# A change to a kernel

A Trainium2 kernel in Tile. Each change is traced through the code before it is run; then its result is given, and at the end why.

## The reference

~~~python
import numpy as np
import jax
import jax.numpy as jnp
def _softmax(x, axis=-1):
    return jax.nn.softmax(x, axis=axis)
def _gelu(x):
    return jax.nn.gelu(x, approximate=True)
def _silu(x):
    return jax.nn.silu(x)
def _sigmoid(x):
    return jax.nn.sigmoid(x)
def _layernorm(x, axis=-1, eps=1e-5):
    m = jnp.mean(x, axis=axis, keepdims=True)
    v = jnp.var(x, axis=axis, keepdims=True)
    return (x - m) / jnp.sqrt(v + eps)
def _scatter_add(tgt, idx, src, axis=0):
    return tgt.at[idx].add(src)
def _segment_sum(src, seg, n):
    return jax.ops.segment_sum(src, seg, n)
kernel_name = 'mk_conv_preact_d2_conv_nchw48_bc757a'
def setup_inputs(seed: int = 0):
    np.random.seed(seed)
    _w = jnp.asarray
    def _rec_inputs():
        import jax
        import jax.numpy as jnp
        _gk = jax.random.key(seed)
        x = -0.0004039 + 1 * jax.random.normal(jax.random.fold_in(_gk, 1), (32, 48, 64, 128), jnp.float32)
        return x
    x = _rec_inputs()
    def _L0_conv_setup():
        import jax, jax.numpy as jnp
        import numpy as np
        B, C, H, W = (32, 48, 64, 128)
        K = 5
        def _conv1d(x, w, b):
            y = jax.lax.conv_general_dilated(x, w, window_strides=(1,), padding=[(2, 2)], dimension_numbers=('NCH', 'OIH', 'NCH'))
            return y + b[None, :, None]
        key = jax.random.key(seed)
        ks = jax.random.split(key, 7)
        s = 0.02
        return {'x': jax.random.normal(ks[0], (B, C, H, W), dtype=jnp.float32), 'down_w': jax.random.normal(ks[1], (C, C, K), dtype=jnp.float32) * s, 'down_b': jax.random.normal(ks[2], (C,), dtype=jnp.float32) * s, 'right_w': jax.random.normal(ks[3], (C, C, K), dtype=jnp.float32) * s, 'right_b': jax.random.normal(ks[4], (C,), dtype=jnp.float32) * s, 'left_w': jax.random.normal(ks[5], (C, C, K), dtype=jnp.float32) * s, 'left_b': jax.random.normal(ks[6], (C,), dtype=jnp.float32) * s}
    _L0_conv_all = _L0_conv_setup()
    _L0_conv_in = {k: v for k, v in _L0_conv_all.items() if k in ('down_w', 'down_b', 'right_w', 'right_b', 'left_w', 'left_b', )}
    del _L0_conv_all
    def _L1_conv_setup():
        import jax, jax.numpy as jnp
        import numpy as np
        B, C, H, W = (32, 48, 64, 128)
        K = 5
        def _conv1d(x, w, b):
            y = jax.lax.conv_general_dilated(x, w, window_strides=(1,), padding=[(2, 2)], dimension_numbers=('NCH', 'OIH', 'NCH'))
            return y + b[None, :, None]
        key = jax.random.key(seed)
        ks = jax.random.split(key, 7)
        s = 0.02
        return {'x': jax.random.normal(ks[0], (B, C, H, W), dtype=jnp.float32), 'down_w': jax.random.normal(ks[1], (C, C, K), dtype=jnp.float32) * s, 'down_b': jax.random.normal(ks[2], (C,), dtype=jnp.float32) * s, 'right_w': jax.random.normal(ks[3], (C, C, K), dtype=jnp.float32) * s, 'right_b': jax.random.normal(ks[4], (C,), dtype=jnp.float32) * s, 'left_w': jax.random.normal(ks[5], (C, C, K), dtype=jnp.float32) * s, 'left_b': jax.random.normal(ks[6], (C,), dtype=jnp.float32) * s}
    _L1_conv_all = _L1_conv_setup()
    _L1_conv_in = {k: v for k, v in _L1_conv_all.items() if k in ('down_w', 'down_b', 'right_w', 'right_b', 'left_w', 'left_b', )}
    del _L1_conv_all
    return {
        "x": x,
        "L0_conv_down_w": _L0_conv_in["down_w"],
        "L0_conv_down_b": _L0_conv_in["down_b"],
        "L0_conv_right_w": _L0_conv_in["right_w"],
        "L0_conv_right_b": _L0_conv_in["right_b"],
        "L0_conv_left_w": _L0_conv_in["left_w"],
        "L0_conv_left_b": _L0_conv_in["left_b"],
        "L1_conv_down_w": _L1_conv_in["down_w"],
        "L1_conv_down_b": _L1_conv_in["down_b"],
        "L1_conv_right_w": _L1_conv_in["right_w"],
        "L1_conv_right_b": _L1_conv_in["right_b"],
        "L1_conv_left_w": _L1_conv_in["left_w"],
        "L1_conv_left_b": _L1_conv_in["left_b"],
    }
def reference(x, L0_conv_down_w, L0_conv_down_b, L0_conv_right_w, L0_conv_right_b, L0_conv_left_w, L0_conv_left_b, L1_conv_down_w, L1_conv_down_b, L1_conv_right_w, L1_conv_right_b, L1_conv_left_w, L1_conv_left_b):
    import jax
    import jax.numpy as jnp
    def _L0_conv_ref(x, down_w, down_b, right_w, right_b, left_w, left_b):
        import jax, jax.numpy as jnp
        import numpy as np
        B, C, H, W = (32, 48, 64, 128)
        K = 5
        def _conv1d(x, w, b):
            y = jax.lax.conv_general_dilated(x, w, window_strides=(1,), padding=[(2, 2)], dimension_numbers=('NCH', 'OIH', 'NCH'))
            return y + b[None, :, None]
        Bb, Cc, Hh, Ww = x.shape
        def step(w, b):
            def f(carry, inp):
                nxt = inp + _conv1d(carry, w, b)
                return (nxt, nxt)
            return f
        xs = jnp.moveaxis(x, 2, 0)
        d0 = xs[0]
        _, d_rest = jax.lax.scan(step(down_w, down_b), d0, xs[1:])
        D = jnp.concatenate([d0[None], d_rest], 0)
        seq = jnp.concatenate([D[Hh - 3::-1], D[Hh - 1:Hh]], 0)
        u0 = D[Hh - 1]
        _, u_rest = jax.lax.scan(step(down_w, down_b), u0, seq)
        U = jnp.concatenate([u0[None], u_rest], 0)[::-1]
        ws = jnp.moveaxis(jnp.moveaxis(U, 0, 2), 3, 0)
        r0 = ws[0]
        _, r_rest = jax.lax.scan(step(right_w, right_b), r0, ws[1:])
        R = jnp.concatenate([r0[None], r_rest], 0)
        l0 = R[Ww - 1]
        _, l_rest = jax.lax.scan(step(left_w, left_b), l0, R[Ww - 2::-1])
        L = jnp.concatenate([l0[None], l_rest], 0)[::-1]
        return jnp.moveaxis(L, 0, 3)
    def _L1_conv_ref(x, down_w, down_b, right_w, right_b, left_w, left_b):
        import jax, jax.numpy as jnp
        import numpy as np
        B, C, H, W = (32, 48, 64, 128)
        K = 5
        def _conv1d(x, w, b):
            y = jax.lax.conv_general_dilated(x, w, window_strides=(1,), padding=[(2, 2)], dimension_numbers=('NCH', 'OIH', 'NCH'))
            return y + b[None, :, None]
        Bb, Cc, Hh, Ww = x.shape
        def step(w, b):
            def f(carry, inp):
                nxt = inp + _conv1d(carry, w, b)
                return (nxt, nxt)
            return f
        xs = jnp.moveaxis(x, 2, 0)
        d0 = xs[0]
        _, d_rest = jax.lax.scan(step(down_w, down_b), d0, xs[1:])
        D = jnp.concatenate([d0[None], d_rest], 0)
        seq = jnp.concatenate([D[Hh - 3::-1], D[Hh - 1:Hh]], 0)
        u0 = D[Hh - 1]
        _, u_rest = jax.lax.scan(step(down_w, down_b), u0, seq)
        U = jnp.concatenate([u0[None], u_rest], 0)[::-1]
        ws = jnp.moveaxis(jnp.moveaxis(U, 0, 2), 3, 0)
        r0 = ws[0]
        _, r_rest = jax.lax.scan(step(right_w, right_b), r0, ws[1:])
        R = jnp.concatenate([r0[None], r_rest], 0)
        l0 = R[Ww - 1]
        _, l_rest = jax.lax.scan(step(left_w, left_b), l0, R[Ww - 2::-1])
        L = jnp.concatenate([l0[None], l_rest], 0)[::-1]
        return jnp.moveaxis(L, 0, 3)
    def _gn(v, G=16, eps=1e-5):
        B_, C_, H_, W_ = v.shape
        g = v.reshape(B_, G, C_ // G, H_, W_)
        m = jnp.mean(g, axis=(2, 3, 4), keepdims=True)
        s = jnp.var(g, axis=(2, 3, 4), keepdims=True)
        return ((g - m) / jnp.sqrt(s + eps)).reshape(v.shape)
    def _ln_c(v, eps=1e-6):
        m = jnp.mean(v, axis=1, keepdims=True)
        s = jnp.var(v, axis=1, keepdims=True)
        return (v - m) / jnp.sqrt(s + eps)
    def _ln_t(v, eps=1e-5):
        m = jnp.mean(v, axis=-1, keepdims=True)
        s = jnp.var(v, axis=-1, keepdims=True)
        return (v - m) / jnp.sqrt(s + eps)
    def _to_tokens(v):
        B_, C_, H_, W_ = v.shape
        return v.reshape(B_, C_, H_ * W_).transpose(0, 2, 1)
    def _from_tokens(t, like):
        B_, C_, H_, W_ = like.shape
        return t.transpose(0, 2, 1).reshape(B_, C_, H_, W_)
    x = x + _L0_conv_ref(_gn(x), L0_conv_down_w, L0_conv_down_b, L0_conv_right_w, L0_conv_right_b, L0_conv_left_w, L0_conv_left_b)
    x = x + _L1_conv_ref(_gn(x), L1_conv_down_w, L1_conv_down_b, L1_conv_right_w, L1_conv_right_b, L1_conv_left_w, L1_conv_left_b)
    return x
~~~

## The kernel

This version passes the check below. Parts that the changes do not touch are left out, as marked.

~~~python
from contextlib import ExitStack
import concourse.bass as bass
import concourse.tile as tile
from concourse import mybir
from concourse._compat import with_exitstack
F32 = mybir.dt.float32
AF = mybir.ActivationFunctionType
ALU = mybir.AluOpType
C = 48
ODD = 64
P = ODD + C
TAPS = 5
GROUPS = 16
GN_EPS = 1e-5
SIDES = (slice(0, C), slice(ODD, ODD + C))
GB = 8
E8 = 8
FULL = 128
NG = E8 * C // FULL
NQ = 4
LOAD = 16
DOWN, RIGHT, LEFT = range(3)
PIECES = (
# ... lines 24 to 34 left out
PRODUCTS = (
# ... lines 36 to 45 left out
PHASES = (
# ... lines 47 to 60 left out
def kernel_body(
    ctx: ExitStack,
    tc: tile.TileContext,
    x: bass.AP,
    w: bass.AP,
# ... lines 66 to 68 left out
):
    nc = tc.nc
    B, _, H, W = x.shape
    NK = W // E8
    NH = H // E8
    KQ = NK // NQ
    WQ = W // NQ
    N = NK * GB
    RUN = KQ * GB
    LINE = E8 * RUN
    UNIT = NH * LINE
    SLOT = 2 * NG * UNIT
    HALF = H // 2
    NGRP = B // GB
    BN = 512
    NBN = H * W // (2 * BN)
    CHANNEL = H * W * GB
    PAD = 1024
    assert N == FULL and SLOT == NG * HALF * N and SLOT == 6 * UNIT
    cpool = ctx.enter_context(tc.tile_pool(name="cpool", bufs=1))
    stat_pool = ctx.enter_context(tc.tile_pool(name="stat", bufs=1))
    dram = ctx.enter_context(tc.tile_pool(name="dram", bufs=1, space=bass.MemoryType.DRAM))
    ps_step = ctx.enter_context(
        tc.tile_pool(name="ps_step", bufs=1, space=bass.MemoryType.PSUM)
    )
    ps_rows = ctx.enter_context(
        tc.tile_pool(name="ps_rows", bufs=1, space=bass.MemoryType.PSUM)
    )
    ps_stat = ctx.enter_context(
        tc.tile_pool(name="ps_stat", bufs=1, space=bass.MemoryType.PSUM)
    )
    def const(shape, name):
        return cpool.tile(shape, F32, tag=name, name=name)
    arena = const([FULL, 3 * SLOT + 4 * UNIT], "arena")
    slot = [arena[:, i * SLOT : (i + 1) * SLOT] for i in range(3)]
    stage = arena[:, 3 * SLOT :].rearrange("p (i n) -> p i n", i=4)
    wt = {k: const([FULL, NG, NG * FULL], f"w{k}") for k in ("right", "left")}
    downs = const([FULL, 2, NG, NG * FULL], "downs")
    wt |= {f"down{i}": downs[:, i] for i in range(2)}
    bd = const([FULL, NG, 2, 3], "bd")
    mask_sb = const([P, P], "mask_sb")
    maskp = const([P, NG, FULL], "maskp")
    mask_in = const([FULL, NG, P], "mask_in")
    last = const([FULL, NG * N], "last")
    junk = const([FULL, BN], "junk")
    def kept(name):
        return [
            dram.tile([C, CHANNEL + PAD], F32, tag=f"{name}{g}", name=f"{name}{g}")[:, 0:CHANNEL]
            for g in range(NGRP)
        ]
    source = [kept("xin"), kept("mid")]
    ups = [kept("upa"), kept("upb")]
    taps = [
        [dram.tile([C, TAPS, C], F32, tag=f"taps{i}{j}", name=f"taps{i}{j}") for j in range(3)]
        for i in range(2)
    ]
    spill = [
        dram.tile([2 * NG, FULL, UNIT], F32, tag=f"spill{i}", name=f"spill{i}")
        for i in range(4)
    ]
    HELD = (2, 1, 0)
    held = {
        j: dram.tile([C, 2 * CHANNEL // NQ], F32, tag=f"held{j}", name=f"held{j}") for j in HELD
    }
    def by_row(t, e, h0, h1):
        t = t.rearrange("c (i q a e n) -> e a c i q n", i=E8, q=NQ, a=NH, e=E8)[e, h0 // E8]
        return t[:, h0 % E8 : h0 % E8 + h1 - h0].rearrange("c i q n -> c (i q) n")
    def lines(t, h0, h1):
        t = t.rearrange("c (i q a n) -> a c i q n", i=E8, q=NQ, a=NH)[h0 // E8]
        return t[:, h0 % E8 : h0 % E8 + h1 - h0].rearrange("c i q n -> c (i q) n")
    def by_col(t, e, j):
        return t.rearrange("c (i q n) -> i q c n", i=E8, q=NQ)[e, j]
    def dma(dst, src, queue=None):
        (queue or nc.sync).dma_start(dst, src)
    tail = {}
    def in_order(fn, *args):
        traced = nc.cur_bb.bb.instructions
        n = len(traced)
        fn(*args)
        for ins in traced[n:]:
            if ins.engine in tail:
                tc.add_manual_dep(
                    ins,
                    tail[ins.engine].name,
                    mybir.DependencyInfo(
                        mybir.DependencyClass.NoSync, mybir.DependencyReason.DATA
                    ),
                    reason="in_order",
                )
            tail[ins.engine] = ins
    def pieces(o):
        return [(e, c0, c1, p0) for e, c0, c1, g, p0 in PIECES if g == o]
    coeffs = {}
    def slots(k):
        return (0, 1, 2) if k % 2 == 0 else (2, 1, 0)
    def load_weights(key: str, layer: int, way: int, dma=dma):
        t = taps[layer][way]
        for j in range(TAPS):
            d, si = divmod(TAPS - 1 - j, 2)
            dma(t[:, j], w[SIDES[si], layer, way, d, SIDES[0]])
        nc.gpsimd.memset(wt[key], 0.0)
        for e, c0, c1, i, p0 in PIECES:
            to = C * (e - TAPS // 2) - FULL * (i - 1)
            dma(
                wt[key][p0 : p0 + c1 - c0, i, to : to + TAPS * C],
                t[c0:c1].rearrange("c k m -> c (k m)"),
            )
    def load_constants(dma):
        dma(mask_sb, mask)
        for e, c0, c1, o, p0 in PIECES:
            dma(bd[p0 : p0 + c1 - c0, o], bias[c0:c1])
            dma(mask_in[p0 : p0 + c1 - c0, o], mask[c0:c1])
    def spread_masks():
        for e, c0, c1, o, p0 in PIECES:
            nc.gpsimd.tensor_copy(maskp[:, o, p0 : p0 + c1 - c0], mask_sb[:, c0:c1])
        nc.gpsimd.tensor_scalar(mask_in, mask_in, 2.0 / E8, None, ALU.mult)
    def stat_tile(shape, name, key):
        return stat_pool.tile(shape, F32, tag=name, name=f"{name}_{key}")
    def scaling(key, layer, g, averages, masks):
        n = len(masks)
        yield from averages(key)
        mean_p, var_p = averages.result
        def average(ps, rhs):
            for i in range(n):
                nc.tensor.matmul(ps, masks[i], rhs[:, i], start=i == 0, stop=i == n - 1)
        def expand(ps, rhs):
            for o in range(NG):
                nc.tensor.matmul(ps[:, o], maskp[:, o], rhs, start=True, stop=True)
        def small(name):
            return stat_tile([FULL, NG, GB], name, key)
        ps = ps_stat.tile([FULL, 2 * NG + 2, GB], F32, tag="ps_stat", name=f"ps_{key}")
        average(ps[0:P, 0], mean_p)
        yield
        mean_c = stat_tile([P, GB], "mean_c", key)
        nc.vector.tensor_copy(mean_c, ps[0:P, 0])
        yield
        expand(ps[:, 1 : 1 + NG], mean_c)
        yield
        mean = small("mean")
        nc.vector.tensor_copy(mean, ps[:, 1 : 1 + NG])
        at = mean if n > 1 else mean_c.unsqueeze(1)
        np_ = FULL if n > 1 else P
        spare = small("dev")
        dev = spare[0:np_, 0:n]
        nc.vector.tensor_tensor(dev, mean_p, at, ALU.subtract)
        nc.vector.tensor_tensor(dev, dev, dev, ALU.mult)
        nc.vector.tensor_tensor(dev, dev, var_p, ALU.add)
        yield
        average(ps[0:P, 1 + NG], dev)
        yield
        var_c = stat_tile([P, GB], "var_c", key)
        nc.vector.tensor_copy(var_c, ps[0:P, 1 + NG])
        yield
        expand(ps[:, 2 + NG :], var_c)
        yield
        var = small("var")
        nc.vector.tensor_scalar(var, ps[:, 2 + NG :], GN_EPS, None, ALU.add)
        std = small("std")
        nc.scalar.activation(std, var, AF.Sqrt)
        yield
        yield
        r0 = std
        nc.vector.reciprocal(r0, std)
        t0 = spare
        nc.vector.tensor_tensor(t0, var, r0, ALU.mult)
        nc.vector.tensor_tensor(t0, t0, r0, ALU.mult)
        yield
        nc.vector.tensor_scalar(t0, t0, -0.5, 1.5, ALU.mult, ALU.add)
        scale, offset = (
            stat_pool.tile(
                [FULL, NG, GB], F32, tag=f"{t}{layer}{g}", name=f"{t}{layer}{g}"
            )
            for t in ("scale", "offset")
        )
        nc.vector.tensor_tensor(scale, r0, t0, ALU.mult)
        nc.vector.scalar_tensor_tensor(offset, mean, -1.0, scale, ALU.mult, ALU.mult)
        coeffs[layer, g] = scale, offset
    class InputStats:
        def __init__(self, key, nv):
            self.nv = nv
            if nv:
                self.st = stat_tile([P, nv, NBN * 6], "bn", key)
            if nv < GB:
                self.sum, self.neg, self.dev2 = (
                    stat_tile([P, GB, NBN], f"{n}_x", key)[:, nv:] for n in ("sum", "neg", "dev2")
                )
        def take(self, i, nat, b):
            for n in range(nat.shape[-1] // BN):
                at = slice(6 * (i + n), 6 * (i + n + 1))
                nc.vector.bn_stats(self.st[:, b, at], nat[:, b, n * BN : (n + 1) * BN])
# ... lines 259 to 310 left out
        def __init__(self, key):
            self.st = stat_tile([FULL, NG * GB, NQ * 6], "bn", key)
        def take(self, j, g, nat, b):
            view = nat.rearrange("p (n b) -> p b n", b=GB)
            nc.vector.bn_stats(self.st[:, g * GB + b, 6 * j : 6 * (j + 1)], view[:, b])
        def __call__(self, key):
            mv = stat_tile([FULL, NG, GB, 2], "mv_r", key)
            for g in range(NG):
                for b in range(GB):
                    nc.vector.bn_aggr(mv[:, g, b], self.st[:, g * GB + b])
                yield
            self.result = mv[:, :, :, 0], mv[:, :, :, 1]
    class ResultStatsA:
        def __init__(self, key):
            self.sum, self.neg, self.dev2 = (
                stat_tile([FULL, NG * GB, NQ], n, key) for n in ("sum", "neg", "dev2")
            )
# ... lines 328 to 346 left out
        def __call__(self, key):
# ... lines 348 to 353 left out
            nc.vector.tensor_tensor(
                dev, dev, mean.unsqueeze(2).to_broadcast([FULL, NG * GB, NQ]), ALU.add
            )
            nc.vector.tensor_tensor(dev, dev, dev, ALU.mult)
            yield
            nc.vector.scalar_tensor_tensor(
                dev, self.dev2, 1.0 / n, dev, ALU.mult, ALU.add
            )
            var = stat_tile([FULL, NG * GB], "var_r", key)
            nc.vector.tensor_reduce(var, dev, mybir.AxisListType.X, ALU.add)
            nc.vector.tensor_scalar(var, var, 1.0 / NQ, None, ALU.mult)
            yield
            self.result = tuple(t.rearrange("p (g b) -> p g b", g=NG) for t in (mean, var))
    x_masks = [mask_sb]
    r_masks = [mask_in[:, g] for g in range(NG)]
    def take_in(g, h0, nat):
        n = nat.shape[-1] // W
        for s in range(2):
            h = h0 + s * n
            if n < E8:
                dma(
                    nat[SIDES[s]],
                    x[g * GB : (g + 1) * GB, :, h : h + n].rearrange("b c h w -> c b (h w)"),
                )
            else:
                for b in range(GB):
                    take_batch(g, b, h, s, nat)
    def take_batch(g, b, h, s, nat):
        n = nat.shape[-1] // W
        dma(nat[SIDES[s], b], x[g * GB + b, :, h : h + n].rearrange("c h w -> c (h w)"))
    def permute(nat, r0, perm, engines):
        rows = perm.shape[-1] // (W * GB)
        src = nat.rearrange("p b (r q k e) -> p r q e k b", q=NQ, k=KQ, e=E8)
        dst = perm.rearrange("p (r q e k b) -> p r q e k b", r=rows, q=NQ, e=E8, b=GB)
        for i in range(rows * NQ):
            r, q = divmod(i, NQ)
            eng = engines[i * len(engines) // (rows * NQ)]
            copy = eng.copy if eng is nc.scalar else eng.tensor_copy
            copy(dst[:, r, q], src[:, r0 + r, q])
    def put_out(g, h, perm, stride):
        n = perm.shape[-1] // (W * GB)
        for s in range(2):
            dma(
                lines(source[0][g], h + s * stride, h + s * stride + n),
                perm[SIDES[s]].rearrange("p (m n) -> p m n", n=LINE),
            )
    def row_views(k):
        return [slot[i].rearrange("p (o h n) -> p o h n", o=NG, h=HALF) for i in slots(k)]
    def row(k, h):
        return row_views(k)[h // HALF][:, :, h % HALF]
    def move_rows(k, h0, h1, to_dram):
        _, layer, g = PHASES[k]
        view = row_views(k)[h0 // HALF]
        t = (ups if to_dram else source)[layer][g]
        for h in range(h0, h1, E8):
            end = min(h1, h + E8)
            for o in range(NG):
                for e, c0, c1, p0 in pieces(o):
                    here = view[p0 : p0 + c1 - c0, o, h % HALF : h % HALF + end - h]
                    here = here.rearrange("p h (q n) -> p (h q) n", q=NQ)
                    there = by_row(t, e, h, end)[c0:c1]
                    if to_dram:
                        dma(there, here)
                    else:
                        dma(here, there)
    def scale_rows(k, h0, h1):
        _, layer, g = PHASES[k]
        scale, offset = coeffs[layer, g]
        view = row_views(k)[h0 // HALF][:, :, h0 % HALF : h0 % HALF + h1 - h0]
        view = view.rearrange("p o h (k b) -> p o b h k", b=GB)
        for b in range(GB):
            for o in range(NG):
                args = view[:, o, b], scale[:, o, b : b + 1], offset[:, o, b : b + 1]
                nc.scalar.activation(
                    args[0], args[0], AF.Identity, bias=args[2], scale=args[1]
                )
    def scale_at_once(k, h0, h1, eng):
        _, layer, g = PHASES[k]
        view = row_views(k)[h0 // HALF][:, :, h0 % HALF : h0 % HALF + h1 - h0]
        view = view.rearrange("p o h (k b) -> p o (h k) b", b=GB)
        for t, op in zip(coeffs[layer, g], (ALU.mult, ALU.add)):
            t = t.unsqueeze(2).to_broadcast([FULL, NG, (h1 - h0) * NK, GB])
            eng.tensor_tensor(view, view, t, op)
    UNITS = [(g, half) for g in range(NG) for half in range(2)]
    def quarter(k, j):
        return slot[slots(k)[j % 3]].rearrange("p (o s n) -> p s o n", s=2, o=NG)
    def load_unit(k, j, i, a0=0, a1=NH, e0=0, e1=E8, queue=None):
        _, layer, pair = PHASES[k]
        o, half = UNITS[i]
        part = slice(a0 * LINE, a1 * LINE)
        for e, c0, c1, p0 in pieces(o):
            if not e0 <= e < e1:
                continue
            dma(
                quarter(k, j)[p0 : p0 + c1 - c0, half, o, part],
                by_col(ups[layer][2 * pair + half], e, j)[c0:c1, part],
                queue,
            )
    def spill_unit(k, i, back):
        _, layer, pair = PHASES[k]
        o, half = UNITS[i]
        here, there = quarter(k, 0)[:, half, o], spill[2 * layer + pair][i]
        if back:
            dma(here, there)
        else:
            dma(there, here)
    HH = NH // 2
    def load_residual(k, j, i, nat):
        _, layer, pair = PHASES[k]
        if layer == 0:
            o, half = UNITS[i]
            t = source[0][2 * pair + half]
            for e, c0, c1, p0 in pieces(o):
                dma(nat[p0 : p0 + c1 - c0], by_col(t, e, j)[c0:c1])
            return
        o, r = divmod(i, 2)
        view = nat.rearrange("p (s n) -> p s n", s=2)
        part = slice(r * HH * LINE, (r + 1) * HH * LINE)
        for e, c0, c1, p0 in pieces(o):
            for s in range(2):
                dma(
                    view[p0 : p0 + c1 - c0, s],
                    by_col(source[1][2 * pair + s], e, j)[c0:c1, part],
                    nc.scalar,
                )
    def add_residual(k, j, i, nat):
        o, half = UNITS[i]
        unit = quarter(k, j)[:, half, o]
        nc.gpsimd.tensor_tensor(unit, unit, nat, ALU.add)
    def keep_result(k, j, i):
        _, layer, pair = PHASES[k]
        o, half = UNITS[i]
        for e, c0, c1, p0 in pieces(o):
            dma(
                by_col(source[1][2 * pair + half], e, j)[c0:c1],
                quarter(k, j)[p0 : p0 + c1 - c0, half, o],
            )
    def add_permuted(k, j, i, nat, perm, engines):
        o, r = divmod(i, 2)
        res = quarter(k, j)[:, :, o].rearrange(
            "p s (a e k b) -> p a s b k e", a=NH, e=E8, b=GB
        )[:, r * HH : (r + 1) * HH]
        inp = nat.rearrange("p (s a e k b) -> p a s b k e", s=2, a=HH, e=E8, b=GB)
        dst = perm.rearrange("p (a s b k e) -> p a s b k e", a=HH, s=2, b=GB, e=E8)
        for a in range(HH):
            for s in range(2):
                engines[(2 * a + s) % len(engines)].tensor_tensor(
                    dst[:, a, s], res[:, a, s], inp[:, a, s], ALU.add
                )
    def store_result(k, j, i, perm):
        pair = PHASES[k][2]
        o, r = divmod(i, 2)
        both = out[2 * pair * GB : 2 * (pair + 1) * GB]
        dst = both.rearrange("b c (a e) w -> e a c b w", e=E8)[..., j * WQ : (j + 1) * WQ]
        src = perm.rearrange("p (a b n) -> p a b n", a=HH, b=2 * GB)
        for a in range(HH):
            for e, c0, c1, p0 in pieces(o):
                to = nc.sync if a < HH // 2 else nc.scalar
                dma(dst[e, r * HH + a, c0:c1], src[p0 : p0 + c1 - c0, a], to)
    def hold_result(j, i, perm):
        o, r = divmod(i, 2)
        n = 2 * GB * WQ
        dst = held[j].rearrange("c (a e n) -> e c a n", e=E8, n=n)[:, :, r * HH : (r + 1) * HH]
        for e, c0, c1, p0 in pieces(o):
            dma(dst[e, c0:c1], perm[p0 : p0 + c1 - c0].rearrange("p (a n) -> p a n", n=n))
    def let_result(j, b, part):
        src = held[j][part].rearrange("c (h b n) -> b (c h) n", b=2 * GB, n=WQ)
        dst = out[b, part].rearrange("c h w -> (c h) w")
        dma(dst[:, j * WQ : (j + 1) * WQ], src[b])
    def step(key, weights, b_at, src, inp, dst, whole, part):
        ps = [
            ps_step.tile([FULL, N], F32, tag=f"step{o}", name=f"step{o}_{key}")
            for o in range(NG)
        ]
        left = [sum(1 for p in PRODUCTS if p[1] == o) for o in range(NG)]
        seen = [0] * NG
        for i, o, s in PRODUCTS:
            seen[o] += 1
            nc.tensor.matmul(
                part(whole(ps[o]), -s),
                weights[:, i, FULL * (o - NG * s - i + 1) : FULL * (o - NG * s - i + 2)],
                part(src(i), s),
                start=seen[o] == 1,
                stop=seen[o] == left[o],
            )
            if seen[o] == left[o]:
                layer, way = b_at
                nc.vector.scalar_tensor_tensor(
                    dst(o),
                    whole(ps[o]),
                    bd[:, o, layer, way : way + 1],
                    inp(o),
                    ALU.add,
                    ALU.add,
                )
    def row_step(k, h, prev, inp, name):
        _, layer, g = PHASES[k]
        def part(t, s):
            return t[:, max(0, s) * GB : N + min(0, s) * GB]
        step(
            f"{layer}{g}{name}{h}",
            wt[f"down{layer}"],
            (layer, DOWN),
            lambda i: prev[:, i],
            lambda o: inp[:, o],
            lambda o: row(k, h)[:, o],
            lambda ps: ps,
            part,
        )
    def col_step(k, way, v0, v1):
        _, layer, pair = PHASES[k]
        def col(v):
            kb, e = divmod(v, E8)
            j, kk = divmod(kb, KQ)
            view = slot[slots(k)[j % 3]].rearrange(
                "p (o m e k b) -> p o e k m b", o=NG, e=E8, k=KQ, b=GB
            )
            return lambda o: view[:, o, e, kk]
        def part(t, s):
            t = t.rearrange("p (s a) b -> p s a b", s=2)
            return t[:, :, max(0, s) : NH + min(0, s)] if s else t
        step(
            f"{layer}{pair}{'drl'[way]}{v1}",
            wt["right" if way == RIGHT else "left"],
            (layer, way),
            col(v0),
            col(v1),
            col(v1),
            lambda ps: ps.rearrange("p (m b) -> p m b", b=GB),
            part,
        )
    def scans(k):
        if PHASES[k][0] == "rows":
            for h in range(1, H):
                yield lambda h=h: row_step(k, h, row(k, h - 1), row(k, h), "d")
            end = last.rearrange("p (o n) -> p o n", o=NG)
            for h in range(H - 2, -1, -1):
                yield lambda h=h: row_step(
                    k, h, row(k, h + 1), row(k, h - 1) if h else end, "u"
                )
        else:
# ... lines 595 to 599 left out
    def at(t, fn, *args):
        agenda.append((t, len(agenda), fn, args))
    def spread(t, gen, every):
        def go(t):
            if next(gen, "end") != "end":
                at(t + every, go, t + every)
                agenda.sort(key=lambda a: a[:2])
        at(t, go, t)
    def plan_input(g, times, work, lag, nats, perms):
        stats = InputStats(f"x{g}", GB // 2 if g == 1 else 0)
        rows = nats[0].shape[-1] // W
        ahead, pieces_of = len(nats), rows * W // BN
        per = rows * W * GB // perms[0].shape[-1]
        for j, t in enumerate(times):
            nat = nats[j % ahead]
            if j == 0 and g > 1:
                at(t - 7, take_in, g, 0, nat)
            for i in range(per):
                perm, r = perms[i % len(perms)], i * rows // per
                at(t + i * work / per, permute, nat, r, perm, [nc.gpsimd])
                at(t + i * work / per + 4, put_out, g, 2 * rows * j + r, perm, rows)
            for b in range(stats.nv):
                at(t + lag + 1.25 * b, stats.take, pieces_of * j, nat, b)
            at(t + lag, stats.take_others, pieces_of * j, nat)
            if j + ahead < len(times):
                free = t + max(work, lag + 1.25 * stats.nv, 7)
                at(free, take_in, g, 2 * rows * (j + ahead), nat)
        spread(t + work + lag + (0, 0, 8, 5)[g], scaling(f"x{g}", 0, g, stats, x_masks), 1)
    def plan_rows(k, t0, prev):
# ... lines 629 to 642 left out
        for h0, h1 in zip(cuts, cuts[1:]):
            t = t0 + 2 * (H - 1) - h0
            if k == 0:
                t += 24 if h0 >= HALF else 40
            elif not following:
                t = t0 + 92 + 5 * (H - h1) / E8 + (34 if h1 <= HALF else 0)
            at(t, move_rows, k, h0, h1, True)
        at(
            t0 + H - 1,
            nc.gpsimd.tensor_copy,
            last.rearrange("p (o n) -> p o n", o=NG),
            row(k, H - 1),
        )
    def follows(k):
        _, layer, pair = PHASES[k]
        return PHASES[k - 1] == ("rows", layer, 2 * pair + 1)
    def plan_cols(k, t0, prev):
        _, layer, pair = PHASES[k]
        n = 2 * NG
        after = prev == "cols"
        for i in range(n):
            if follows(k) and UNITS[i][1] == 1:
                other = nc.scalar
                at(t0 - 31 + i, load_unit, k, 0, i, 4, NH, 0, E8, other)
                at(t0 - 13 + i, load_unit, k, 0, i, 2, 4, 0, E8, other)
                at(t0 - 6 + i / n, load_unit, k, 0, i, 1, 2, 0, E8, other)
# ... lines 669 to 677 left out
            at(t0 + 50 + 2 * i, load_unit, k, 3, i)
        final = k == len(PHASES) - 1
        left = t0 + W - 1
        end = left + W - 1
        for i in range(n):
            at(left + 64 + 2 * i, spill_unit, k, i, True)
        units = []
        for n_done, j in enumerate((3, 2, 1, 0)):
            every = 4.5
            if j == 0 and PHASES[k + 1 if not final else k][0] == "rows":
                every = 7
            units += [(left + 34 + 32 * n_done + every * i, j, i) for i in range(n)]
        stats = None
        if layer == 0:
            stats = ResultStatsV(f"r{2 * pair}"), ResultStatsA(f"r{2 * pair + 1}")
        tiles = [stage[:, i] for i in range(4)]
        nats, perms = (tiles, None) if layer == 0 else (tiles[0:2], tiles[2:4])
        if layer:
            nats.append(downs.rearrange("p i g n -> p (i g n)")[:, 0:UNIT])
        ahead = len(nats)
        for u, (t, j, i) in enumerate(units):
            nat = nats[u % ahead]
            o, half = UNITS[i]
            if u < ahead:
                at(left + 16, load_residual, k, j, i, nat)
            elif not (final and j == 0):
                at(units[u - ahead][0] + (3 if layer == 0 else 4.9), load_residual, k, j, i, nat)
            if layer == 0:
                at(t, add_residual, k, j, i, nat)
                at(t + 4, keep_result, k, j, i)
                unit = quarter(k, j)[:, half, o]
                if half == 0:
                    for b in range(GB):
                        at(t + 5 + b, stats[0].take, j, o, unit, b)
                else:
                    at(t + 1, stats[1].take, j, o, unit)
            elif not (final and j == 0):
                perm = perms[u % 2]
                at(t, add_permuted, k, j, i, nat, perm, [nc.gpsimd])
                if final or j not in held:
                    at(t + 5, store_result, k, j, i, perm)
                else:
                    at(t + 5, hold_result, j, i, perm)
        if layer == 0:
            t = units[-1][0] + 14
            g = 2 * pair
            spread(t, scaling(f"r{g}", 1, g, stats[0], r_masks), 1)
            spread(t + 20, scaling(f"r{g + 1}", 1, g + 1, stats[1], r_masks), 1)
        if layer and not final:
            for n in range(len(HELD) * 4 * GB):
                n_done, i = divmod(n, 4 * GB)
                part = slice(i % 2 * C // 2, (i % 2 + 1) * C // 2)
                at(end + 63 + 0.95 * n, let_result, HELD[n_done], i // 2, part)
        if final:
            at(left + 97, last_loads, k)
            at(end + 4, last_results, k)
    def last_tiles(k):
        s = slot[slots(k)[2]].rearrange("p (i n) -> p i n", i=2 * NG)
        return [s[:, i] for i in range(2 * NG)]
    def last_loads(k):
        for i, nat in enumerate(last_tiles(k)):
            load_residual(k, 0, i, nat)
    def last_results(k):
        for i, nat in enumerate(last_tiles(k)):
            o, r = divmod(i, 2)
            part = slice(r * HH * LINE, (r + 1) * HH * LINE)
            unit = quarter(k, 0)[:, :, o, part]
            nat = nat.rearrange("p (s n) -> p s n", s=2)
            nc.vector.tensor_tensor(unit, unit, nat, ALU.add)
            src = unit.rearrange("p s (a e k b) -> p a s b k e", a=HH, e=E8, b=GB)
            perm = stage[:, i % 4]
            dst = perm.rearrange("p (a s b k e) -> p a s b k e", a=HH, s=2, b=GB, e=E8)
            for a in range(HH):
                for s in range(2):
                    eng = (nc.scalar, nc.gpsimd, nc.vector)[(2 * a + s) % 8 % 3]
                    copy = eng.copy if eng is nc.scalar else eng.tensor_copy
                    copy(dst[:, a, s], src[:, a, s])
            store_result(k, 0, i, perm)
    starts = [0]
    for kind, *_ in PHASES:
        starts.append(starts[-1] + 2 * ((H if kind == "rows" else W) - 1))
    for k, (kind, layer, _) in enumerate(PHASES):
        (plan_rows if kind == "rows" else plan_cols)(k, starts[k], PHASES[k - 1][0])
    def wide_nat(i0, n):
        return arena[0:P, i0 : i0 + GB * n * W].rearrange("p (b m) -> p b m", b=GB)
    tiles = [stage[0:P, i] for i in range(4)]
    nats1 = [wide_nat(2 * SLOT + i * UNIT * 4, 8) for i in range(2)]
    plan_input(1, [starts[0] + 38 + 13 * j for j in range(4)], 11, 5, nats1, tiles[2:4])
    nats = [wide_nat(3 * SLOT, 4)]
    times = [starts[2] + 16 + 13.5 * j for j in range(8)]
    plan_input(2, times, 6, 6, nats, tiles[2:4])
    times = [t + 15 * j for t in (starts[3] + 42, starts[4] + 24) for j in range(4)]
    plan_input(3, times, 6, 7, nats, tiles[2:4])
    def more_weights(key, layer, way):
        load_weights(key, layer, way)
    at(starts[1] + 20, more_weights, "right", 0, RIGHT)
    at(starts[1] + 24, more_weights, "left", 0, LEFT)
    at(starts[3] + 10, more_weights, "down1", 1, DOWN)
    at(starts[7] + 50, more_weights, "right", 1, RIGHT)
    at(starts[7] + 54, more_weights, "left", 1, LEFT)
    def first_group():
        later = []
        def hold(dst, src):
            later.append((dst, src))
        def let_go(n):
            for _ in range(min(n, len(later))):
                dma(*later.pop(0))
        spare = {k: wt[k].rearrange("p i n -> p (i n)") for k in ("down1", "right", "left")}
        to_row = [spare["right"][0:C, i * FULL : (i + 1) * FULL] for i in range(9)]
        to_row += [spare["left"][0:C, 0:FULL]]
        one = last[0:C, 0 : C + 1]
        ident = dram.tile([C, C + 1], F32, tag="ident", name="ident")
        square = ident.rearrange("c n -> (c n)")[0 : C * C].rearrange("(c n) -> c n", n=C)
        def make_ident():
            nc.vector.memset(one, 0.0)
            nc.vector.memset(spare["right"], 0.0)
            nc.vector.memset(spare["left"], 0.0)
            dma(ident, one)
            nc.vector.memset(one[:, 0:1], 1.0)
            dma(ident[:, 0:1], one[:, 0:1])
            for m, (e, c0, c1, o, p0) in zip(to_row, PIECES):
                hold(m[c0:c1, p0 : p0 + c1 - c0], square[c0:c1, c0:c1])
        rows = HALF // 2
        parts = [wide_nat(SLOT + i * 2 * HALF * N * 2, rows) for i in range(2)]
        for b in range(2 * GB):
            i, b = divmod(b, GB)
            (nc.vector if b % 2 else nc.gpsimd).memset(parts[i][32:64, b], 0.0)
        def take(i, b):
            for s in range(2):
                take_batch(0, b, i * HALF + s * rows, s, parts[i])
        stats = InputStats("x0", GB)
        perms = [spare["down1"][0:P, 0 : W * GB]]
        perms += [row_views(0)[0][0:P, o, 24:32].rearrange("p h n -> p (h n)") for o in range(NG)]
        more = [spare[k][0:P, 0 : W * GB] for k in ("down1", "right", "left")]
        more += [slot[2][0:P, i * W * GB : (i + 1) * W * GB] for i in range(4)]
        def permute_row(i, r, *engines):
            ring = more if i else perms
            permute(parts[i], r, ring[r % len(ring)], engines)
        def put_row(i, r):
            ring = more if i else perms
            put_out(0, i * HALF + r, ring[r % len(ring)], rows)
        def rows_by_product(h0, n):
            src = parts[0][0:C].rearrange("p b (r k e) -> p e r k b", k=NK, e=E8)
            for o in range(NG):
                ps = ps_rows.tile([FULL, n * N], F32, tag=f"rows{o}", name=f"rows{o}_{h0}")
                mine = [(e, m) for m, (e, _, _, g, _) in zip(to_row, PIECES) if g == o]
                for i, (e, m) in enumerate(mine):
                    nc.tensor.matmul(
                        ps.rearrange("p (r k b) -> p r k b", r=n, b=GB),
                        m,
                        src[:, e, h0 : h0 + n],
                        start=i == 0,
                        stop=i == len(mine) - 1,
                    )
                nc.scalar.copy(
                    row_views(0)[0][:, o, h0 : h0 + n],
                    ps.rearrange("p (r n) -> p r n", n=N),
# ... lines 835 to 848 left out
        for r in range(8, 12):
            permute_row(0, r, nc.gpsimd, nc.scalar)
        for r in range(8, 12):
            put_row(0, r)
# ... lines 853 to 897 left out
    def catch_up(t):
        while agenda and agenda[0][0] <= t:
            _, _, fn, args = agenda.pop(0)
            in_order(fn, *args)
# ... lines 902 to 907 left out
_WAYS = ("down", "right", "left")
# ... lines 909 to 911 left out
    for layer in range(2):
# ... lines 913 to 923 left out
def _group_mask(np):
    group = np.full(P, -1)
    for s in SIDES:
        group[s] = np.arange(C) // (C // GROUPS)
    same = (group[:, None] == group[None, :]) & (group[:, None] >= 0)
    return np.where(same, np.float32(GROUPS / (2 * C)), np.float32(0))
def kernel(**inputs):
# ... lines 931 to 937 left out
    args = [
        nc.dram_tensor(name, a.shape, mybir.dt.from_np(a.dtype), kind="ExternalInput").ap()
        for name, a in arrays.items()
    ]
    args.append(nc.dram_tensor("out_0", x.shape, F32, kind="ExternalOutput").ap())
# ... lines 943 to 947 left out
~~~

## The check

Each version is built for the chip and then run in the instruction-level simulator with its race detector on. The run must end, and the outputs must be finite and agree with the reference within bounds. A version can fail by a data race, a semaphore race, a deadlock, NaN or inf, wrong values, a read of memory that it has not written, or a refusal by the build. The simulator fills memory that was never written with NaN and refuses most reads of bytes that still belong to an earlier tile. Tile gives a tile its slot at its first write; tiles of one tag take their slots in the order in which the code first writes them, while other ready work may be reordered; a deadlock over slots is found when the kernel is built.

## Change 1, to the kernel above

~~~diff
--- before.py
+++ after.py
@@ -128,7 +128,9 @@
     ]
     HELD = (2, 1, 0)
     held = {
-        j: dram.tile([C, 2 * CHANNEL // NQ], F32, tag=f"held{j}", name=f"held{j}") for j in HELD
+        (j, half): dram.tile([NG, FULL, UNIT], F32, tag=f"held{j}{half}", name=f"held{j}{half}")
+        for j in HELD
+        for half in range(2)
     }
     def by_row(t, e, h0, h1):
         t = t.rearrange("c (i q a e n) -> e a c i q n", i=E8, q=NQ, a=NH, e=E8)[e, h0 // E8]
@@ -457,25 +459,12 @@
             dma(here, there)
         else:
             dma(there, here)
-    HH = NH // 2
     def load_residual(k, j, i, nat):
         _, layer, pair = PHASES[k]
-        if layer == 0:
-            o, half = UNITS[i]
-            t = source[0][2 * pair + half]
-            for e, c0, c1, p0 in pieces(o):
-                dma(nat[p0 : p0 + c1 - c0], by_col(t, e, j)[c0:c1])
-            return
-        o, r = divmod(i, 2)
-        view = nat.rearrange("p (s n) -> p s n", s=2)
-        part = slice(r * HH * LINE, (r + 1) * HH * LINE)
+        o, half = UNITS[i]
+        t = source[layer][2 * pair + half]
         for e, c0, c1, p0 in pieces(o):
-            for s in range(2):
-                dma(
-                    view[p0 : p0 + c1 - c0, s],
-                    by_col(source[1][2 * pair + s], e, j)[c0:c1, part],
-                    nc.scalar,
-                )
+            dma(nat[p0 : p0 + c1 - c0], by_col(t, e, j)[c0:c1], nc.scalar if layer else None)
     def add_residual(k, j, i, nat):
         o, half = UNITS[i]
         unit = quarter(k, j)[:, half, o]
@@ -488,38 +477,31 @@
                 by_col(source[1][2 * pair + half], e, j)[c0:c1],
                 quarter(k, j)[p0 : p0 + c1 - c0, half, o],
             )
-    def add_permuted(k, j, i, nat, perm, engines):
-        o, r = divmod(i, 2)
-        res = quarter(k, j)[:, :, o].rearrange(
-            "p s (a e k b) -> p a s b k e", a=NH, e=E8, b=GB
-        )[:, r * HH : (r + 1) * HH]
-        inp = nat.rearrange("p (s a e k b) -> p a s b k e", s=2, a=HH, e=E8, b=GB)
-        dst = perm.rearrange("p (a s b k e) -> p a s b k e", a=HH, s=2, b=GB, e=E8)
-        for a in range(HH):
-            for s in range(2):
-                engines[(2 * a + s) % len(engines)].tensor_tensor(
-                    dst[:, a, s], res[:, a, s], inp[:, a, s], ALU.add
-                )
+    def by_image(t):
+        return t.rearrange("p (a e k b) -> p a b k e", a=NH, e=E8, b=GB)
+    def by_w(t):
+        return t.rearrange("p (a b k e) -> p a b k e", a=NH, b=GB, e=E8)
+    def add_permuted(k, j, i, nat, perm):
+        o, half = UNITS[i]
+        res = by_image(quarter(k, j)[:, half, o])
+        for a in range(NH):
+            nc.gpsimd.tensor_tensor(by_w(perm)[:, a], res[:, a], by_image(nat)[:, a], ALU.add)
+    def in_output(j, g, e):
+        t = out[g * GB : (g + 1) * GB].rearrange("b c (a e) w -> e (c a) b w", e=E8)
+        return t[e, :, :, j * WQ : (j + 1) * WQ]
     def store_result(k, j, i, perm):
         pair = PHASES[k][2]
-        o, r = divmod(i, 2)
-        both = out[2 * pair * GB : 2 * (pair + 1) * GB]
-        dst = both.rearrange("b c (a e) w -> e a c b w", e=E8)[..., j * WQ : (j + 1) * WQ]
-        src = perm.rearrange("p (a b n) -> p a b n", a=HH, b=2 * GB)
-        for a in range(HH):
-            for e, c0, c1, p0 in pieces(o):
-                to = nc.sync if a < HH // 2 else nc.scalar
-                dma(dst[e, r * HH + a, c0:c1], src[p0 : p0 + c1 - c0, a], to)
+        o, half = UNITS[i]
+        for e, c0, c1, p0 in pieces(o):
+            dst = in_output(j, 2 * pair + half, e)[c0 * NH : c1 * NH]
+            src = perm[p0 : p0 + c1 - c0].rearrange("p (a b n) -> p a b n", a=NH, b=GB)
+            dma(dst.rearrange("(c a) b n -> c a b n", a=NH), src)
     def hold_result(j, i, perm):
-        o, r = divmod(i, 2)
-        n = 2 * GB * WQ
-        dst = held[j].rearrange("c (a e n) -> e c a n", e=E8, n=n)[:, :, r * HH : (r + 1) * HH]
-        for e, c0, c1, p0 in pieces(o):
-            dma(dst[e, c0:c1], perm[p0 : p0 + c1 - c0].rearrange("p (a n) -> p a n", n=n))
-    def let_result(j, b, part):
-        src = held[j][part].rearrange("c (h b n) -> b (c h) n", b=2 * GB, n=WQ)
-        dst = out[b, part].rearrange("c h w -> (c h) w")
-        dma(dst[:, j * WQ : (j + 1) * WQ], src[b])
+        o, half = UNITS[i]
+        dma(held[j, half][o], perm, nc.scalar)
+    def let_result(j, half, e):
+        src = held[j, half].rearrange("o p (a b n) -> (o p a) b n", a=NH, b=GB)
+        dma(in_output(j, half, e), src[e * C * NH : (e + 1) * C * NH])
     def step(key, weights, b_at, src, inp, dst, whole, part):
         ps = [
             ps_step.tile([FULL, N], F32, tag=f"step{o}", name=f"step{o}_{key}")
@@ -713,8 +695,8 @@
                     at(t + 1, stats[1].take, j, o, unit)
             elif not (final and j == 0):
                 perm = perms[u % 2]
-                at(t, add_permuted, k, j, i, nat, perm, [nc.gpsimd])
-                if final or j not in held:
+                at(t, add_permuted, k, j, i, nat, perm)
+                if final or j not in HELD:
                     at(t + 5, store_result, k, j, i, perm)
                 else:
                     at(t + 5, hold_result, j, i, perm)
@@ -723,11 +705,12 @@
             g = 2 * pair
             spread(t, scaling(f"r{g}", 1, g, stats[0], r_masks), 1)
             spread(t + 20, scaling(f"r{g + 1}", 1, g + 1, stats[1], r_masks), 1)
+        if layer:
+            at(left + 10, nc.scalar.copy, junk[:, 0:1], quarter(k, 3)[:, 0, 0, RUN - 1 : RUN])
         if layer and not final:
-            for n in range(len(HELD) * 4 * GB):
-                n_done, i = divmod(n, 4 * GB)
-                part = slice(i % 2 * C // 2, (i % 2 + 1) * C // 2)
-                at(end + 63 + 0.95 * n, let_result, HELD[n_done], i // 2, part)
+            todo = [(j, half, e) for j in HELD for half in range(2) for e in range(E8)]
+            for n, what in enumerate(todo):
+                at(end + 63 + 1.9 * n, let_result, *what)
         if final:
             at(left + 97, last_loads, k)
             at(end + 4, last_results, k)
@@ -739,19 +722,14 @@
             load_residual(k, 0, i, nat)
     def last_results(k):
         for i, nat in enumerate(last_tiles(k)):
-            o, r = divmod(i, 2)
-            part = slice(r * HH * LINE, (r + 1) * HH * LINE)
-            unit = quarter(k, 0)[:, :, o, part]
-            nat = nat.rearrange("p (s n) -> p s n", s=2)
+            o, half = UNITS[i]
+            unit = quarter(k, 0)[:, half, o]
             nc.vector.tensor_tensor(unit, unit, nat, ALU.add)
-            src = unit.rearrange("p s (a e k b) -> p a s b k e", a=HH, e=E8, b=GB)
             perm = stage[:, i % 4]
-            dst = perm.rearrange("p (a s b k e) -> p a s b k e", a=HH, s=2, b=GB, e=E8)
-            for a in range(HH):
-                for s in range(2):
-                    eng = (nc.scalar, nc.gpsimd, nc.vector)[(2 * a + s) % 8 % 3]
-                    copy = eng.copy if eng is nc.scalar else eng.tensor_copy
-                    copy(dst[:, a, s], src[:, a, s])
+            for a in range(NH):
+                eng = (nc.scalar, nc.gpsimd, nc.vector)[a % 3]
+                copy = eng.copy if eng is nc.scalar else eng.tensor_copy
+                copy(by_w(perm)[:, a], by_image(unit)[:, a])
             store_result(k, 0, i, perm)
     starts = [0]
     for kind, *_ in PHASES:
~~~

### Trace

1. Hunks in order.
- `held` becomes six DRAM tiles `[NG, FULL, UNIT]`, keyed `(j, half)`.
- `HH` goes. `load_residual` loads one whole unit `(o, half)` for both layers, on `nc.scalar` for layer 1.
- `by_image`, `by_w` and `in_output` are new. `add_permuted` is GpSimd only. `store_result` is one DMA per piece on `nc.sync`. `hold_result` is one DMA on `nc.scalar`. `let_result` is DRAM to DRAM per `(j, half, e)`.
- The call sites change, with `j not in HELD`.
- A new `nc.scalar.copy` writes `junk[:, 0:1]` from quarter 3 at `left + 10`. There are 48 `let_result` calls spaced 1.9.
- `last_results` works per `(o, half)`, with 8 copies.

2. Constants. NK=16, NH=8, KQ=4, WQ=32, N=128, RUN=32, LINE=256, UNIT=2048, NG=3, SLOT=12288, CHANNEL=65536. No PSUM tile or SBUF tile is added.

3. A view mismatch in unchanged code. `quarter` reads a slot as `(o s n)` and `col` reads it as `(o m e k b)` with m=16=(s a). So a unit is `(a e k b)` = 8·8·4·8 = 2048, matching `by_image`. The partition index within the three `o` groups is e_h·48+c, because `load_unit` places `by_col(..., e, j)[c0:c1]` at `p0`. Thus h = 8a+e_h, and w = 32j + 8k + e.

4. `load_residual`, layer 1. `by_col(t, e, j)` is `[48, 65536/32 = 2048]`, and `nat` is `[128, 2048]` for the `stage` tiles, the `downs` view and `last_tiles`. The shapes agree. Who wrote `source[1][2*pair+half]`? `keep_result` of layer 0 writes `by_col(source[1][2 * pair + half], e, j)[c0:c1]` for every j, i and piece, which are exactly these slices. The pieces of `o` fill all 128 partitions, since 8·48 = 384 = 3·128, so `nat` is fully written before the add.

5. `add_permuted`. For each a, dst `[128, b, k, e]` sits at a·256 + b·32 + k·8 + e. The inputs sit at a·256 + e·32 + k·8 + b. All are fp32 SBUF operands with three free dims, starting at partition 0, so they are legal on GpSimd. The eight values of a cover the 2048 elements of `perm`, and `perm` becomes `(a b w')` with w' = 8k+e.

6. Ring timing. In_order traces in agenda order and Tile derives the dependencies from that order. Units are at left+34+32·n_done+4.5·i.
- `perms[u % 2]` is written at t and read at t+5. Its next write, by u+2, comes at t+9 within a quarter, or t+14 across a boundary (u=5 at 56.5, u=7 at 70.5).
- `nats[u % 3]` is reloaded at `units[u-3][0] + 4.9`, which is after that unit's add and before unit u's add at +13.5 or later.
- Is quarter j complete for every row when a whole unit is now read at once? The left scan advances over w, and each step writes all m=16 and all o. A quarter is therefore done for both halves and all a together: 31 steps for j=3, before left+34.

7. `in_output`. `(c a)` merges c (stride 8192) with a (stride 8·128 = 1024, count 8). Since 8·1024 = 8192, the merge is contiguous, and the result is `[384, 8, 32]`.

8. `store_result`. The slice `[c0*8 : c1*8]` splits back to `[c, a, b, n]`, with strides 8192, 1024, 393216 and 1. The source is `[p, a, b, n]`, contiguous within the partition. The group `2 * pair + half` covers images 8g..8g+7, and element (c, a, b, n) lands at h = 8a+e, w = 32j+n, as in step 3. Is a four-dim destination legal? The old store had three dims per DMA. Here c and a stay mergeable to `[(c a), b, n]`, and the SBUF side keeps its partition in dim 0. The Trainium skill, "DMA: Bandwidth & Descriptors", does not give a dim limit for trn2, so a refusal is possible but not established. Descriptors number at most 48·64 = 3072 runs of 128 B per DMA, far under that page's 65,535 per engine. Every destination element is named once.

9. `hold_result` and `let_result`.
- `held[j, half][o]` is `[128, 2048]`, the same as `perm`.
- The merged row is (o·128+p)·8+a. The slice `e*384 : (e+1)*384` is (e·48+c)·8+a, provided o·128+p0 = 48e+c0. PIECES is left out. The printed `FULL`-based weight offset `C * (e - TAPS // 2) - FULL * (i - 1)` places output (e, c) at column 48e+c - FULL * (i - 1) of the `NG * FULL` range, and `step` slices that range by o with the same shift. That gives the same dense order.
- For e=0, rows 0..383 come from o=0, p 0..47. For e=2, flat indices 96..143 span o=0 and o=1. For e=7, flat indices 336..383 end at o=2, p 127.
- `in_output(j, half, e)` uses `half` as the group, so images 0..15. It runs only for `layer and not final`. The old code wrote `out[b]` with b = i//2 in 0..15, which fixes that phase as pair 0. The final phase stores groups 2 and 3 directly.
- Coverage for pair 0: j=3 is stored and j=2, 1, 0 are held and released, over 3·2·8 = 48 DMAs of 3072 runs each.

10. Order of hold against let. The last hold (j=0, i=5) is at left+130+5·7+5 = left+170 at most. The lets start at end+63 = left+190, and the last is at end+63+89.3, inside the old span of 90.25. Each let reads a tile already fully written by three holds in trace order. The writer is on the scalar queue and the reader on sync; queue order gives nothing here, and the ordering comes from Tile's tracking of the `dram.tile` RAW.

11. The new `nc.scalar.copy`. It reads element 31 of unit (0, 0) in quarter 3, so a=0, e=0, k=3, b=7, which is w=120. Quarter 3 shares slot `slots(k)[0]` with quarter 0; it was loaded at `t0 + 50 + 2 * i` and updated by the scan, so the bytes are written and finite. The left step for w=120 comes near left+7, and either side of it the access is tracked. `junk` is only scratch in what is printed; its other users in `take_others` and `take` are left out. On ACT its neighbours are the residual loads at left+16, which it merely delays. It waits on a vector op that was traced earlier, so no cycle forms.

12. `last_loads` and `last_results`. The tiles lie in `slots(k)[2]`, quarter 2's slot. Its last add is at left+66+22.5 = left+88.5, before left+97. `perm = stage[:, i % 4]` is reused at i=4 and i=5 after the traced stores of i=0 and i=1. Copy and store layouts match steps 5 and 8. No printed use of `HH` remains.

13. Removed work. No manual waits existed in the removed blocks.

14. Weighing. No indexing, ordering or unwritten-read fault was found. The riskiest new access is `let_result`'s read of `held[j, half]`. It is closed by `dma(held[j, half][o], perm, nc.scalar)` being traced at least 20 ticks earlier, with the flat index 48e+c matching. The residual risk is a build refusal of the four-dim store. The forecast is a pass.

Verdict before the run: it passes the check (chance of passing: 80 in 100).

### Result

The version passed the check. It also gave the right result on a Trainium2 chip.

## Why change 1 passed

A near version produced NaN or inf:

~~~text
NonfiniteError: held20_108 has 98304 nan elements, 100%
~~~

From that version to this one:

~~~diff
--- before.py
+++ after.py
@@ -129,5 +129,5 @@
     HELD = (2, 1, 0)
     held = {
-        (j, half): dram.tile([E8 * C, UNIT], F32, tag=f"held{j}{half}", name=f"held{j}{half}")
+        (j, half): dram.tile([NG, FULL, UNIT], F32, tag=f"held{j}{half}", name=f"held{j}{half}")
         for j in HELD
         for half in range(2)
@@ -499,8 +499,8 @@
     def hold_result(j, i, perm):
         o, half = UNITS[i]
-        dma(held[j, half][o * FULL : (o + 1) * FULL], perm, nc.scalar)
+        dma(held[j, half][o], perm, nc.scalar)
     def let_result(j, half, e):
-        src = held[j, half][e * C : (e + 1) * C].rearrange("c (a b n) -> (c a) b n", a=NH, b=GB)
-        dma(in_output(j, half, e), src)
+        src = held[j, half].rearrange("o p (a b n) -> (o p a) b n", a=NH, b=GB)
+        dma(in_output(j, half, e), src[e * C * NH : (e + 1) * C * NH])
     def step(key, weights, b_at, src, inp, dst, whole, part):
         ps = [
@@ -697,5 +697,5 @@
                 perm = perms[u % 2]
                 at(t, add_permuted, k, j, i, nat, perm)
-                if final or j not in held:
+                if final or j not in HELD:
                     at(t + 5, store_result, k, j, i, perm)
                 else:
~~~

The most fragile place is the branch choosing between storing and holding a layer-1 unit. The change rekeys `held` from `j` to `(j, half)`, so the old test `j not in held` changes meaning. A bare integer never equals a tuple key, so the test is true for every j. `if final or j not in HELD:` restores it: in the non-final phase j=3 is stored and j=2, 1, 0 go to `hold_result`.

The near version kept `j not in held`. Every unit of the non-final layer-1 phase went to `store_result`, `hold_result` was never scheduled, and the `let_result` calls still read `held`. The first entry of `todo` is (2, 0, 0), which reads `held20`, the tile in the message. The count is one slice of the tile: `E8 * C` × UNIT = 384 × 2048 = 786432 would be all of it, while 98304 = 48 × 2048 is the e=0 slice `[e * C : (e + 1) * C]`, 100% NaN.

The rule comes from the code (dictionary membership) plus the check's NaN fill of unwritten memory. The two tile shapes are the same bytes: row o·128+p of `[384, 2048]` is `[o][p]`. The original kernel had the same line, protected by integer keys. On a chip the releases would likely overwrite correct output for images 0 to 15 (not run).

The trace in hindsight. The forecast was right. Steps 9 and 10 decided it by confirming that each `held` tile is filled by three holds before its release. Step 1 noted `j not in HELD` without saying why the tuple keys require it, and step 14 credited the hold DMA rather than that branch. Step 6's "u=5 at 56.5, u=7 at 70.5" holds when recounted (34+22.5; 66+4.5). Step 3's heading, "A view mismatch in unchanged code", is false: its own lines show that the two views agree. Step 9 inferred the dense order 48e+c without PIECES; step 11 relied on left-out users of `junk`. The pass settles step 8's doubt: the four-dim store builds and ran correctly on the chip.

To carry over. When a change rekeys a dictionary of buffers, recheck every `in`/`not in` test on it, since a silently flipped branch can drop the writer while the reader stays scheduled.
